# A change to a kernel

A Trainium2 kernel in raw Bass. Each change is traced through the code before it is run; then its result is given, and at the end why.

## The inputs

The reference program's inputs, by name, type and shape:

~~~text
L0_attn_a_x: float32 [2, 1024, 128]
L0_attn_a_w_qkv: float32 [384, 128]
L0_attn_a_w_proj: float32 [128, 128]
L0_attn_a_b_proj: float32 [128]
L0_attn_a_lambda_q1: float32 [4]
L0_attn_a_lambda_k1: float32 [4]
L0_attn_a_lambda_q2: float32 [4]
L0_attn_a_lambda_k2: float32 [4]
L0_attn_a_sub_norm_w: float32 [8]
L0_attn_b_Wq: float32 [128, 128]
L0_attn_b_Wk: float32 [128, 128]
L0_attn_b_Wv: float32 [128, 128]
L0_attn_b_Wo: float32 [128, 128]
L0_attn_b_bo: float32 [128]
L0_ffn_centroids: float32 [64, 128]
L0_ffn_expert_biases: float32 [64]
L0_ffn_Ws_up: float32 [128, 64]
L0_ffn_Ws_down: float32 [64, 128]
L0_ffn_W_up: float32 [64, 128, 64]
L0_ffn_W_down: float32 [64, 64, 128]
~~~

## The kernel

This version passes the check below. Parts that the changes do not touch are left out, as marked.

~~~python
from contextlib import ExitStack
import numpy as np
import concourse.bass as bass
from concourse import mybir
F32 = mybir.dt.float32
F32R = mybir.dt.float32r
BF16 = mybir.dt.bfloat16
ALU = mybir.AluOpType
ACT = mybir.ActivationFunctionType
AX_X = mybir.AxisListType.X
P = 128
BATCH, SEQ, DIM = 2, 1024, 128
NT = BATCH * SEQ // P
TB = SEQ // P
TOK = BATCH * SEQ
BANK = 512
NCH = TOK // BANK
# ... lines 18 to 22 left out
GPB = SUBS // R
NG = BATCH * GPB
# ... lines 25 to 32 left out
QPG = 2 * TB
NQ = NG * QPG
# ... lines 35 to 37 left out
LOOPS = (NQ - BODY) // BODY
# ... lines 39 to 41 left out
SCALE_B = float(1.0 / np.sqrt(HD_B))
S0 = HEADS_B
S1 = SEQ // S0
# ... lines 45 to 51 stand in the diff
        for key in quad_items(g):
            index[key] = len(index)
    return index
def quad_items(g):
    items = []
    if 0 <= g + LEAD < NQ:
        items.append(("max", g + LEAD, 0))
    if (g + 3) % QPG == 0 and 0 <= (g + 3) // QPG < NG:
        items.append(("shift", (g + 3) // QPG))
    if g >= 10 and (g - 10) % TB == 0 and (g - 10) // TB < 2 * NG:
        items.append(("out", (g - 10) // TB // 2, (g - 10) // TB % 2))
    if 0 <= g + LEAD < NQ:
# ... lines 64 to 66 left out
ITEMS_PER_BODY = 2 * BODY + 2 + 4
def ring_order(names):
    return {n: i for i, n in enumerate(names)}
# ... lines 70 to 118 stand in the diff
SIDE_ITEM = ring_order([st for k in SIDE_STEPS for st in SIDE[k] if st[0] in (
    "heads_T", "proj", "x_T", "affinity", "gate_T", "y_T", "gram", "gram_k", "q_k", "energy", "mix_T", "v_mix",
# ... lines 121 to 126 stand in the diff
                 w_q, w_k, w_v, w_o, b_o, cent, e_bias, ws_up, ws_down, w_up, w_down, out):
    ctx = ExitStack()
    with ctx:
        used = {}
        def sb(name, shape, dt=F32, where=ctx):
            used[where] = used.get(where, 0) + int(np.prod(shape[1:])) * (2 if dt == BF16 else 4)
            return where.enter_context(nc.sbuf_tensor(name, shape, dt))
        def sem(name):
            return ctx.enter_context(nc.semaphore(name))
        X = sb("X", [P, NT, DIM])
        XC = sb("XC", [P, NT, DIM])
# ... lines 138 to 144 stand in the diff
        WSDH = sb("WSDH", [P, DIM], F32R); WSDL = sb("WSDL", [P, DIM], F32R)
        SEL = sb("SEL", [P, PAIRS * P], F32R)
        ident = sb("ident", [P, P]); identb = sb("identb", [P, P], BF16)
        WQKV = sb("WQKV", [P, 3, DIM]); WPRJ = sb("WPRJ", [P, DIM]); CENT = sb("CENT", [E, DIM])
        WT = sb("WT", [P, 4, DIM])
        CT = sb("CT", [P, E]); WVT = sb("WVT", [P, DIM])
        T8 = sb("T8", [P, HD_B]); H16 = sb("H16", [P, HEADS_B])
        BLK = sb("BLK", [P, DIM])
        WB = sb("WB", [P, 4, DIM])
        BPROJ = sb("BPROJ", [P, DIM]); BO = sb("BO", [P, DIM]); EBIAS = sb("EBIAS", [P, E])
# ... lines 155 to 162 stand in the diff
        O = XT[:].rearrange("p (g t v) -> p g t v", g=NG, t=TB)
        kept = used[ctx]
        prep = ExitStack()
        RAWU = sb("RAWU", [P, E * F], where=prep); RAWD = sb("RAWD", [P, PAIRS * DIM], where=prep)
        PARTS = sb("PARTS", [P, 3, 2, TOK], BF16, where=prep)
        R1 = XC[:, 0:2 * BANK // DIM, :].rearrange("p t c -> p (t c)").rearrange("p (j n) -> p j n", j=2)
        SELF = SQ
# ... lines 170 to 173 left out
        PR = sb("PR", [P, PRING, R, BANK], where=attn)
        KB = sb("KB", [P, 2, R, SEQ], BF16, where=attn)
        QB = sb("QB", [P, 2, SEQ], BF16, where=attn)
        VG = sb("VG", [P, 2, TB, 2, STRIP], where=attn)
        OTS = sb("OTS", [P, 2, BANK], where=attn)
        SHP = sb("SHP", [P, 2, 3 * R * TB], BF16, where=attn)
        SHT = sb("SHT", [3 * R * TB, 2, P], BF16, where=attn)
        ZERO = sb("ZERO", [P, R * TB], where=attn)
        front = used[attn]
        QA = sb("QA", [P, 2, R, SEQ], BF16, where=attn)
        KA = sb("KA", [P, 2, SEQ], BF16, where=attn)
# ... lines 185 to 192 stand in the diff
        EN = sb("EN", [P, HEADS_B]); en_m = sb("en_m", [P, 1]); en_s = sb("en_s", [P, 1]); en_r = sb("en_r", [P, 1])
        MIXT = sb("MIXT", [P, DIM]); MIX = sb("MIX", [P, DIM]); VMIX = sb("VMIX", [P, BATCH, DIM])
        VP = sb("VP", [P, BATCH, S0, S1]); RT = sb("RT", [P, BATCH, SEQ])
        sb("gap", [P, (front - (used[ctx] - kept)) // 4])
        XH = sb("XH", [P, TOK], F32R); XL = sb("XL", [P, TOK], F32R)
        CWT = sb("CWT", [P, 2, BANK], F32R)
# ... lines 199 to 205 stand in the diff
        mixed_d = nc.dram_tensor("mixed_d", (BATCH, S0, HEADS_B, HD_B, S1), F32, kind="Internal").ap()
        shift_d = nc.dram_tensor("shift_d", (2, 3, R, SEQ), BF16, kind="Internal").ap()
        ld_x, ld_w, ld_mix, ld_exp, ld_b = (sem(n) for n in ("ld_x", "ld_w", "ld_mix", "ld_exp", "ld_b"))
        ident_ok, identb_ok, const_ok, sel_f, sel_r = (sem(n) for n in ("ident_ok", "identb_ok", "const_ok", "sel_f", "sel_r"))
# ... lines 210 to 216 stand in the diff
        w_hi, w_lo = sem("w_hi"), sem("w_lo")
        xb_ok = sem("xb_ok")
        qa_ld = [sem(f"qa_ld{u}") for u in range(2)]
        kb_ld = [sem(f"kb_ld{u}") for u in range(2)]
        m_full, m_free, s_full, p_ready = (sem(n) for n in ("m_full", "m_free", "s_full", "p_ready"))
# ... lines 222 to 231 stand in the diff
        z_full, silu_ok, c_full, hf_ok = (sem(n) for n in ("z_full", "silu_ok", "c_full", "hf_ok"))
        hh_ok, hl_ok, down_ok = sem("hh_ok"), sem("hl_ok"), sem("down_ok")
        y_evac = sem("y_evac")
        blk_ok, en_in, en_exp, mix_in = (sem(n) for n in ("blk_ok", "en_in", "en_exp", "mix_in"))
        mix_w = [sem(f"mix_w{b}") for b in range(BATCH)]
        mix_r = [sem(f"mix_r{b}") for b in range(BATCH)]
        stored = sem("stored")
        block = ctx.enter_context(nc.Block())
        @block.sync
        def _(sp):
# ... lines 242 to 249 left out
            sp.dma_start(EBIAS[:], e_bias.partition_broadcast(P)).then_inc(ld_mix, 16)
# ... lines 251 to 313 left out
            for b in range(BATCH):
                sp.wait_ge(side_free, SIDE_ITEM["v_all", 2 * b + 1] + 1)
# ... lines 316 to 321 left out
            for c in range(NCH):
                sp.wait_ge(side_free, SIDE_ITEM["y_T", NCH + c] + 1)
# ... lines 324 to 326 left out
        def _(pool):
            nsteps = [0]
            def link(ins):
                nsteps[0] += 1
                ins.then_inc(pool_step, 1)
                pool.wait_ge(pool_step, nsteps[0])
            link(nc.gpsimd.memset(ident[:], 0.0))
            nc.gpsimd.affine_select(out=ident[:], in_=ident[:], compare_op=ALU.not_equal, fill=1.0, base=0,
# ... lines 335 to 344 left out
            pool.wait_ge(ident_ok, 1)
            nc.gpsimd.tensor_copy(identb[:], ident[:]).then_inc(identb_ok, 1)
# ... lines 347 to 352 stand in the diff
            pool.wait_ge(sq_ok, 1)
            pool.wait_ge(ve_ok, 1)
            for h in range(2):
# ... lines 356 to 359 left out
                for base in (0, -E):
                    ins = nc.gpsimd.affine_select(out=sel, in_=sel, compare_op=ALU.not_equal, fill=1.0,
                                                  base=base - h * PAIRS, pattern=[[-2, PAIRS // 2], [-1, 2], [0, F]],
# ... lines 363 to 373 left out
            def values(u, g):
                pool.wait_ge(a_free, A_ITEM["va", NCH - 1] + 1)
                nc.gpsimd.tensor_copy(
                    VG[:, u, :, :, 0:VD],
                    VALL[:, bass.ds(g, 1), :, :].rearrange("p o t (h d) -> p (o t) h d", d=VD)).then_inc(v_cp, 1)
            def shift_parts(i, s):
                pool.wait_ge(m_free, i * ITEMS_PER_BODY + (ITEM["max", QPG * s + QPG - 1, 1] + 1))
                u, w = s % 2, R * TB
                nc.gpsimd.tensor_tensor(SHP[:, u, 0:w], NEGMAX[:, u, :], ZERO[:], op=ALU.add).then_inc(sh_split, 1)
                pool.wait_ge(sh_split, i * 8 + (4 * s + 1))
                nc.gpsimd.tensor_tensor(SHR[:], NEGMAX[:, u, :], SHP[:, u, 0:w], op=ALU.subtract).then_inc(sh_split, 1)
                pool.wait_ge(sh_split, i * 8 + (4 * s + 2))
                nc.gpsimd.tensor_tensor(SHP[:, u, w:2 * w], SHR[:], ZERO[:], op=ALU.add).then_inc(sh_split, 1)
                pool.wait_ge(sh_split, i * 8 + (4 * s + 3))
                nc.gpsimd.tensor_tensor(SHP[:, u, 2 * w:3 * w], SHR[:], SHP[:, u, w:2 * w], op=ALU.subtract).then_inc(sh_split, 1)
# ... lines 389 to 397 left out
            shift_parts(0, NG - 1)
            for where in SIDE_STEPS:
                for stage, arg in SIDE[where]:
# ... lines 401 to 406 stand in the diff
                        pool.wait_ge(rms_step, arg + 1)
                        nc.gpsimd.tensor_tensor(
                            XC[:, arg * TB:(arg + 1) * TB, :].rearrange("p t (g v) -> p t g v", v=2 * VD),
                            heads.rearrange("p g t v -> p t g v"),
                            SUBW[:].rearrange("p j v -> p (j v)").unsqueeze(1).unsqueeze(1).to_broadcast([P, TB, GPB, 2 * VD]),
                            op=ALU.mult).then_inc(heads_ok, 1)
                    elif stage == "x_T" and arg[0] == "f":
# ... lines 414 to 419 stand in the diff
                        nc.gpsimd.tensor_tensor(tiles, tiles, BO[:].unsqueeze(1).to_broadcast([P, 4, DIM]), op=ALU.add).then_inc(x_biased, 1)
        @block.scalar
        def _(act):
            def evac(key, dst, src):
                n = A_ITEM[key]
                act.wait_ge(a_full, n + 1)
                nc.scalar.activation(dst, src(n % 4), ACT.Copy).then_inc(a_free, 1)
# ... lines 427 to 429 left out
            nc.scalar.activation(CT[:], PS[:, n % 4, 0:E], ACT.Copy)
            nc.scalar.activation(WVT[:], PS[:, n % 4, E:E + DIM], ACT.Copy).then_inc(a_free, 1)
            act.wait_ge(lam_in, 1)
# ... lines 433 to 440 stand in the diff
                for j in range(2):
                    n, cols = D_ITEM["qk", j, c], slice(c * BANK, (c + 1) * BANK)
                    act.wait_ge(d_full, n + 1)
                    nc.scalar.activation(PARTS[:, 0, j, cols], PS[:, 4 + n % 4, :], ACT.Copy).then_inc(qk_hi, 1)
                    act.wait_ge(qk_r1, n + 1)
                    nc.scalar.activation(PARTS[:, 1, j, cols], R1[:, n % 2, :], ACT.Copy).then_inc(qk_mid, 1)
# ... lines 447 to 452 left out
            for dst, src in ((WUH, RAWU), (WDH, RAWD), (WSUH, RAWSU), (WSDH, RAWSD)):
                nc.scalar.activation(dst[:], src[:], ACT.Copy).then_inc(w_hi, 1)
            for h in range(2):
                act.wait_ge(sel_f, h + 1)
                half = PAIRS // 2 * P
                nc.scalar.activation(SEL[:, h * half:(h + 1) * half], SELF[:].rearrange("p t c -> p (t c)"), ACT.Copy).then_inc(sel_r, 1)
# ... lines 459 to 461 left out
            def exp_quad(i, s):
# ... lines 463 to 465 left out
                for r in range(R):
# ... lines 467 to 469 left out
                    if r == 1 and s >= 9 and (s - 9) % TB == 0:
                        evac_out(i, s)
            def evac_out(i, s):
                g, half = (s - 9) // QPG, (s - 9) // TB % 2
# ... lines 474 to 477 left out
                nc.scalar.activation(OTS[:, half, :], PS[:, 7, :], ACT.Copy).then_inc(o_evac, 1)
            def side_evac(item, dst, src, func=ACT.Copy):
                act.wait_ge(side_full, SIDE_ITEM[item] + 1)
                nc.scalar.activation(dst, src, func).then_inc(side_free, 1)
            def side(where):
                bank = TAIL_BANK if isinstance(where, int) else SIDE_BANK
                for item in SIDE.get(where, ()):
                    stage, arg = item
                    if stage == "rms_squares":
                        act.wait_ge(o_done, 2 * GPB * (arg + 1) + 1)
                        if arg:
                            act.wait_ge(rms_r_ok, arg)
# ... lines 490 to 504 stand in the diff
                        if arg[0] == "b" or arg[1] >= NCH:
                            act.wait_ge(xl_ok, arg[1] % NCH + 1)
                        if arg[0] == "b":
                            nc.scalar.activation(XT[:, cols], PS[:, bank, :], ACT.Copy).then_inc(side_free, 1)
                        else:
                            nc.scalar.activation(XT[:, cols], PS[:, bank, :], ACT.Copy)
                            nc.scalar.activation(XH[:, cols], PS[:, bank, :], ACT.Copy).then_inc(xh_ok, 1)
                            act.wait_ge(xh_ok, arg[1] + 1)
                            act.sem_inc(side_free, 1)
                    elif stage == "affinity":
                        side_evac(item, AFF, PS[:, bank, 0:4 * E].rearrange("p (t e) -> p t e", e=E))
                        act.wait_ge(side_free, SIDE_ITEM[item] + 1)
                        nc.scalar.activation(EX, AFF, ACT.Sigmoid).then_inc(ex_ok, 1)
                    elif stage == "gate_T":
                        side_evac(item, CWT[:, arg % 2, :], PS[:, bank, :])
                    elif stage == "soft_exp":
                        act.wait_ge(en_in, arg + 1)
                        nc.scalar.activation(EN[:], EN[:], ACT.Exp, scale=SCALE_B).then_inc(en_exp, 1)
                    elif stage == "v_all":
# ... lines 524 to 531 left out
            for s in range(NQ - BODY + HEAD_Q, NQ):
                exp_quad(0, s)
                side(s)
# ... lines 535 to 550 stand in the diff
                    act.wait_ge(z_full, g + 1)
# ... lines 552 to 563 stand in the diff
            chunk_sum(2 * NCH - 1)
            side((2 * NCH, 0))
        @block.vector
        def _(dve):
            nsteps = [0]
            def link(ins):
# ... lines 570 to 580 stand in the diff
                nc.vector.tensor_tensor(XC[:], X[:], ln_m[:].unsqueeze(2).to_broadcast([P, NT, DIM]), op=ALU.subtract).then_inc(xc_ok, 1)
# ... lines 582 to 590 stand in the diff
            dve.wait_ge(ident_ok, 1)
            link(nc.vector.tensor_reduce(T8[:], ident[:].rearrange("p (a d) -> p d a", d=HD_B), axis=AX_X, op=ALU.add))
            link(nc.vector.tensor_reduce(H16[:], ident[:].rearrange("p (a d) -> p a d", d=HD_B), axis=AX_X, op=ALU.add))
            nc.vector.tensor_copy(BLK[:].rearrange("p (a d) -> p a d", d=HD_B),
                                  H16[:].unsqueeze(2).to_broadcast([P, HEADS_B, HD_B])).then_inc(blk_ok, 1)
            dve.wait_ge(ld_mix, 16 * 9)
            for j in range(2):
                link(nc.vector.tensor_tensor(lam_p[:, j, :], LAM[:, 2 * j, :], LAM[:, 2 * j + 1, :], op=ALU.mult))
            nc.vector.tensor_reduce(lam_s[:], lam_p[:], axis=AX_X, op=ALU.add).then_inc(lam_in, 1)
            link(nc.vector.tensor_scalar(SUBW[:], SUBW[:], 1.0 - LAMBDA_INIT, None, ALU.mult))
# ... lines 601 to 603 left out
            link(nc.vector.tensor_tensor(neg_lam[:], lam_e[:, 1:2], lam_e[:, 0:1], op=ALU.subtract))
            link(nc.vector.tensor_scalar(neg_lam[:], neg_lam[:], -LAMBDA_INIT, None, ALU.add))
            for c in range(NCH):
                for j in range(2):
                    n, cols = D_ITEM["qk", j, c], slice(c * BANK, (c + 1) * BANK)
                    dve.wait_ge(qk_hi, n + 1)
                    nc.vector.tensor_tensor(R1[:, n % 2, :], PS[:, 4 + n % 4, :], PARTS[:, 0, j, cols], op=ALU.subtract).then_inc(qk_r1, 1)
                    dve.wait_ge(qk_r1, n + 1)
                    dve.wait_ge(qk_mid, n + 1)
                    nc.vector.tensor_tensor(PARTS[:, 2, j, cols], R1[:, n % 2, :], PARTS[:, 1, j, cols], op=ALU.subtract).then_inc(qk_lo, 1)
                    dve.wait_ge(qk_lo, n + 1)
            for n, (dst, src, hi) in enumerate(((WUL, RAWU, WUH), (WDL, RAWD, WDH), (WSUL, RAWSU, WSUH), (WSDL, RAWSD, WSDH))):
                dve.wait_ge(w_hi, n + 1)
                nc.vector.tensor_tensor(dst[:], src[:], hi[:].bitcast(F32), op=ALU.subtract).then_inc(w_lo, 1)
# ... lines 618 to 620 left out
            def max_quad(i, s):
                at = i * ITEMS_PER_BODY
                for key in quad_items(s):
# ... lines 624 to 632 left out
                    elif key[0] == "shift":
# ... lines 634 to 636 left out
                        nc.vector.tensor_copy(SHT[:, ga % 2, :], PS[0:3 * R * TB, e, 0:P // 2].bitcast(BF16)).then_inc(m_free, 1)
                    else:
# ... lines 639 to 643 left out
                        nc.vector.reciprocal(RD[:], rows[:, :, VD]).then_inc(rd_ok, 1)
                        dve.wait_ge(rd_ok, ob + 1)
                        second = RD[:].rearrange("p (m s) -> p m s", s=2)[:, :, 1]
                        nc.vector.tensor_scalar(second, second, neg_lam[:], None, ALU.mult).then_inc(rd_ok, 1)
                        dve.wait_ge(rd_ok, ob + 2)
                        nc.vector.tensor_tensor(TM[:], rows[:, :, 0:VD], RD[:].unsqueeze(2).to_broadcast([P, 4 * R, VD]),
                                                op=ALU.mult).then_inc(m_free, 1)
# ... lines 651 to 653 left out
                        nc.vector.tensor_tensor(dst.rearrange("p o t (h v) -> p (o t) h v", v=VD),
                                                tm[:, :, :, 0, :], tm[:, :, :, 1, :], op=ALU.add).then_inc(o_done, 1)
            for s in range(-LEAD, HEAD_Q):
                max_quad(0, s)
            with dve.Fori(0, LOOPS) as i:
# ... lines 659 to 686 stand in the diff
                            dve.wait_ge(xb_ok, 1)
                        else:
                            dve.wait_ge(x_biased, arg + 1)
                        nc.vector.tensor_tensor(tiles, tiles, PS[:, bank, :], op=ALU.add).then_inc(side_free, 1)
                    elif stage == "y_T":
                        tiles = X[:, 4 * (arg % NCH):4 * (arg % NCH) + 4, :].rearrange("p t c -> p (t c)")
                        nc.vector.tensor_tensor(tiles, tiles, PS[:, bank, :], op=ALU.add).then_inc(side_free, 1)
                    elif stage == "stats":
                        n, c = LN[arg], chunk_of(arg)
                        before = {"f": ("proj", c) if arg[1] < NCH else ("out_b", c), "b": ("y_T", c)}[arg[0]]
                        dve.wait_ge(side_free, SIDE_ITEM[before] + 1)
# ... lines 698 to 701 left out
                            last = nc.vector.bn_aggr(ln_mv[:, n % 2, t, :], ln_st[:, n % 2, t, :])
                        link(last)
# ... lines 704 to 735 stand in the diff
                        nc.vector.tensor_copy(GK[:, arg, :], PS[:, bank, 0:DIM]).then_inc(side_free, 1)
                    elif stage == "q_k":
                        by_head = "p (h d) -> p h d"
                        link(nc.vector.tensor_tensor(QK[:].rearrange(by_head, d=HD_B), PS[:, bank, 0:DIM].rearrange(by_head, d=HD_B),
                                                     T8[:].unsqueeze(1).to_broadcast([P, HEADS_B, HD_B]), op=ALU.mult))
                        nc.vector.tensor_reduce(QKR[:], QK[:].rearrange(by_head, d=HD_B), axis=AX_X, op=ALU.add).then_inc(side_free, 1)
                    elif stage == "energy":
                        link(nc.vector.tensor_reduce(en_m[:], PS[:, bank, 0:HEADS_B], axis=AX_X, op=ALU.max))
                        nc.vector.tensor_scalar(EN[:], PS[:, bank, 0:HEADS_B], en_m[:], None, ALU.subtract).then_inc(side_free, 1)
                        dve.wait_ge(side_free, SIDE_ITEM[item] + 1)
                        dve.sem_inc(en_in, 1)
                    elif stage == "soft_mix":
                        dve.wait_ge(en_exp, arg + 1)
                        link(nc.vector.tensor_reduce(en_s[:], EN[:], axis=AX_X, op=ALU.add))
                        link(nc.vector.reciprocal(en_r[:], en_s[:]))
                        link(nc.vector.tensor_scalar(EN[:], EN[:], en_r[:], None, ALU.mult))
                        nc.vector.tensor_tensor(MIXT[:].rearrange("p (h d) -> p h d", d=HD_B),
                                                EN[:].unsqueeze(2).to_broadcast([P, HEADS_B, HD_B]),
                                                T8[:].unsqueeze(1).to_broadcast([P, HEADS_B, HD_B]), op=ALU.mult).then_inc(mix_in, 1)
                    elif stage == "mix_T":
                        nc.vector.tensor_copy(MIX[:], PS[:, bank, 0:DIM]).then_inc(side_free, 1)
                    elif stage == "v_mix":
                        nc.vector.tensor_copy(VMIX[:, arg, :], PS[:, bank, 0:DIM]).then_inc(side_free, 1)
            for s in range(NQ - BODY + HEAD_Q, NQ + 4):
                max_quad(0, s)
                side(s)
            dve.wait_ge(o_done, 2 * NG + 1)
            for n in range(2 * NCH):
                for j in range(UNITS):
                    g, h = n * UNITS + j, n * PAIRS + j
# ... lines 766 to 775 stand in the diff
                    side((n, j))
            low(2 * NCH * UNITS - 1)
            side((2 * NCH, 0))
        @block.tensor
        def _(pe):
            mm = nc.tensor.matmul
# ... lines 782 to 786 left out
            def transposes(tiles):
                def put(n):
                    for j, t in enumerate(tiles):
                        last = nc.tensor.transpose(PS[:, n, j * P:j * P + t.shape[0]], t, ident[0:t.shape[0], 0:t.shape[0]])
# ... lines 791 to 796 left out
            def centroids(n):
                nc.tensor.transpose(PS[:, n, 0:E], CENT[:], ident[0:E, 0:E])
                return nc.tensor.transpose(PS[:, n, E:E + DIM], WB[:, 2, :], ident[:])
            ring("centT", A_ITEM, a_full, a_free, centroids)
            for c in range(NCH):
                pe.wait_ge(xn_ok, c + 1)
                ring(("xT", c), A_ITEM, a_full, a_free, transposes([XC[:, 4 * c + j, :] for j in range(4)]))
            def chunk(w, c):
                return lambda n: mm(PS[:, n, :], w, XT[:, c * BANK:(c + 1) * BANK], start=True, stop=True)
# ... lines 806 to 857 left out
            def weighted_values(i, s):
# ... lines 859 to 861 left out
                if q == 0:
                    pe.wait_ge(v_cp, i * 2 + s // QPG + 1)
                if mt == 0 and s:
                    pe.wait_ge(o_evac, i * 4 + s // TB)
# ... lines 866 to 880 left out
            def side(where):
                bank = TAIL_BANK if isinstance(where, int) else SIDE_BANK
                for item in SIDE.get(where, ()):
# ... lines 884 to 886 left out
                    if SIDE_ITEM[item]:
                        pe.wait_ge(side_free, SIDE_ITEM[item])
                    else:
                        pe.wait_ge(m_free, ITEM["max", NQ - 1, 1] + 1)
                    if stage == "heads_T":
                        pe.wait_ge(heads_ok, arg // 2 + 1)
# ... lines 893 to 895 left out
                    elif stage == "x_T":
                        c = chunk_of(arg)
                        pe.wait_ge(ln_xn, LN[arg] + 1)
# ... lines 899 to 903 left out
                    elif stage == "gate_T":
                        pe.wait_ge(ch_ok, arg + 1)
                        last = transposes([CH[:, j, :] for j in range(4)])(bank)
                    elif stage == "y_T":
                        pe.wait_ge(y_evac, arg + 1)
# ... lines 909 to 923 left out
                    elif stage == "v_mix":
                        last = mm(PS[:, bank, 0:DIM], WVT[:], MIX[:], start=True, stop=True)
                    elif stage == "v_all":
                        last = chunk(VMIX[:, arg // 2, :], arg)(bank)
                    elif stage == "out_b":
# ... lines 929 to 941 left out
            for s in range(NQ - BODY + HEAD_Q, NQ):
# ... lines 943 to 945 left out
            weighted_values(0, NQ - 1)
            for s in range(NQ, NQ + 4):
                quad(0, s, False)
            def split3(dst, ah, al, bh, bl, first, last):
                mm(dst, ah, bh, start=first, stop=False)
                mm(dst, ah, bl, start=False, stop=False)
                return mm(dst, al, bh, start=False, stop=last)
            def up(n, j):
                g, h, cols = n * UNITS + j, n * PAIRS + j, slice(n % NCH * BANK, (n % NCH + 1) * BANK)
                wh, wl = (WUH[:, j * P:(j + 1) * P], WUL[:, j * P:(j + 1) * P]) if j < PAIRS else (WSUH[:], WSUL[:])
                if g >= 3:
# ... lines 957 to 973 stand in the diff
                pe.wait_ge(xl_ok, n + 1)
                pe.wait_ge(side_free, SIDE_ITEM["gate_T", n] + 1)
# ... lines 976 to 983 stand in the diff
_INS = ["L0_attn_a_x", "L0_attn_a_w_qkv", "L0_attn_a_w_proj", "L0_attn_a_b_proj", "L0_attn_a_lambda_q1",
        "L0_attn_a_lambda_k1", "L0_attn_a_lambda_q2", "L0_attn_a_lambda_k2", "L0_attn_a_sub_norm_w",
# ... lines 986 to 988 left out
def kernel(**inputs):
# ... lines 990 to 995 left out
    for name in _INS:
        a = _np.ascontiguousarray(inputs[name])
        arrays[f"in_{name}_dram"] = a
        args.append(nc.dram_tensor(f"in_{name}_dram", a.shape, _mybir.dt.from_np(a.dtype), kind="ExternalInput").ap())
    for i, (shape, dtype) in enumerate(_OUTS):
        dt = _mybir.dt.from_np(_np.dtype(dtype))
        args.append(nc.dram_tensor(f"out_{i}_dram", shape, dt, kind="ExternalOutput").ap())
# ... lines 1003 to 1005 left out
~~~

## The check

Each version is built for the chip and then run in the instruction-level simulator with its race detector on. The run must end, and the outputs must be finite and agree with the reference within bounds. A version can fail by a data race, a semaphore race, a deadlock, NaN or inf, wrong values, a read of memory that it has not written, or a refusal by the build. The simulator fills memory that was never written with NaN and refuses most reads of bytes that still belong to an earlier tile.

## Change 1, to the kernel above

~~~diff
--- before.py
+++ after.py
@@ -45,7 +45,8 @@
 E, F, TOPK = 64, 64, 8
 PAIRS = E // 2
 UNITS = PAIRS + 1
-LAG = 3
+LAG = 4
+HPLACES = LAG + 1
 def max_pass_items():
     index = {}
     for g in range(-LEAD, NQ + 4):
@@ -70,49 +71,48 @@
 A_ITEM = ring_order(["wT", "centT"] + [("xT", c) for c in range(NCH)] + [("va", c) for c in range(NCH)])
 D_ITEM = ring_order([("qk", j, c) for c in range(NCH) for j in range(2)])
 SIDE = {
-    NQ - 19: [("rms_squares", 0)], NQ - 18: [("rms_sums", 0), ("rms_root", 0), ("rms_scale", 0)],
-    NQ - 14: [("heads_T", 0)], NQ - 13: [("proj", 0), ("stats", ("f", 0))],
-    NQ - 12: [("root", ("f", 0)), ("norm", ("f", 0))], NQ - 10: [("x_T", ("f", 0))],
-    NQ - 8: [("affinity", 0), ("top", 0)], NQ - 6: [("gate", 0)], NQ - 3: [("gate_T", 0)],
-    (0, 2): [("rms_squares", 1)], (0, 3): [("heads_T", 1), ("rms_sums", 1)], (0, 4): [("rms_root", 1)],
-    (0, 5): [("proj", 1), ("stats", ("f", 1))], (0, 6): [("root", ("f", 1)), ("rms_scale", 1)],
-    (0, 8): [("norm", ("f", 1))], (0, 11): [("x_T", ("f", 1))], (0, 14): [("affinity", 1)], (0, 15): [("top", 1)],
-    (0, 18): [("gate", 1)], (0, 23): [("gate_T", 1)],
+    NQ - 19: [("rms_squares", 0)], NQ - 18: [("rms_scale", 0)],
+    NQ - 14: [("heads_T", 0)], NQ - 13: [("proj", 0), ("stats", ("f", 0)), ("norm", ("f", 0))],
+    NQ - 11: [("x_T", ("f", 0))], NQ - 9: [("affinity", 0), ("top", 0)], NQ - 8: [("sum", 0)], NQ - 5: [("gate_T", 0)],
+    (0, 3): [("rms_squares", 1)], (0, 4): [("heads_T", 1), ("rms_scale", 1)],
+    (0, 6): [("proj", 1)], (0, 7): [("stats", ("f", 1))],
+    (0, 9): [("norm", ("f", 1))], (0, 12): [("x_T", ("f", 1))], (0, 15): [("affinity", 1)], (0, 17): [("top", 1)],
+    (0, 20): [("sum", 1)], (0, 24): [("gate_T", 1)],
 }
 for n in (1, 2, 4):
-    c = n - 1
     SIDE.update({
         (n, 1): [("heads_T", n + 1)] if n < NCH else [],
         (n, 3): [("proj", n + 1)] if n < NCH else [],
         (n, 4): [("stats", ("f", n + 1))],
-        (n, 6): [("y_T", n - 1)],
-        (n, 8): [("stats", ("b", c))],
-        (n, 9): [("root", ("f", n + 1)), ("root", ("b", c))],
-        (n, 10): [("norm", ("f", n + 1))], (n, 11): [("norm", ("b", c))],
-        (n, 13): [("x_T", ("f", n + 1))], (n, 15): [("x_T", ("b", c))],
-        (n, 17): [("affinity", n + 1)], (n, 18): [("top", n + 1)], (n, 20): [("gate", n + 1)],
-        (n, 25): [("gate_T", n + 1)],
+        (n, 6): [("norm", ("f", n + 1))],
+        (n, 8): [("y_T", n - 1)],
+        (n, 9): [("stats", ("b", n - 1))],
+        (n, 10): [("x_T", ("f", n + 1))],
+        (n, 11): [("norm", ("b", n - 1))],
+        (n, 13): [("affinity", n + 1)], (n, 15): [("x_T", ("b", n - 1)), ("top", n + 1)],
+        (n, 18): [("sum", n + 1)], (n, 22): [("gate_T", n + 1)],
     })
 for n, b in ((2, 0), (4, 1)):
     SIDE.update({
-        (n, 19): [("gram", b)], (n, 21): [("gram_k", b)], (n, 23): [("q_k", b)], (n, 26): [("energy", b)],
-        (n, 27): [("soft_exp", b)], (n, 28): [("soft_mix", b)],
-        (n, 30): [("mix_T", b)], (n, 32): [("v_mix", b)],
-        (n + 1, 2): [("v_all", 2 * b)], (n + 1, 3): [("v_all", 2 * b + 1)],
-        (n + 1, 6): [("y_T", n)],
-        (n + 1, 11): [("out_b", 2 * b)], (n + 1, 12): [("out_b", 2 * b + 1), ("stats", ("f", 2 * b + NCH))],
-        (n + 1, 13): ([("stats", ("b", 2))] if b == 0 else []),
-        (n + 1, 14): [("root", ("f", 2 * b + NCH))] + ([("root", ("b", 2))] if b == 0 else []),
-        (n + 1, 15): [("norm", ("f", 2 * b + NCH))], (n + 1, 16): ([("norm", ("b", 2))] if b == 0 else []),
-        (n + 1, 17): [("x_T", ("f", 2 * b + NCH))], (n + 1, 19): ([("x_T", ("b", 2))] if b == 0 else []),
-        (n + 1, 20): [("affinity", 2 * b + NCH)], (n + 1, 21): [("top", 2 * b + NCH)],
-        (n + 1, 22): [("gate", 2 * b + NCH)], (n + 1, 27): [("gate_T", 2 * b + NCH)],
+        (n, 17): [("gram", b)], (n, 19): [("gram_k", b)], (n, 21): [("q_k", b)], (n, 24): [("energy", b)],
+        (n, 25): [("soft_exp", b)], (n, 26): [("soft_mix", b)],
+        (n, 28): [("mix_T", b)], (n, 30): [("v_mix", b)],
+        (n + 1, 0): [("v_all", 2 * b)], (n + 1, 1): [("v_all", 2 * b + 1)],
+        (n + 1, 7): [("y_T", n)],
+        (n + 1, 10): [("out_b", 2 * b)], (n + 1, 11): [("stats", ("f", 2 * b + NCH))],
+        (n + 1, 12): [("out_b", 2 * b + 1)],
+        (n + 1, 13): [("norm", ("f", 2 * b + NCH))],
+        (n + 1, 15): [("x_T", ("f", 2 * b + NCH))] + ([("stats", ("b", 2))] if b == 0 else []),
+        (n + 1, 17): [("norm", ("b", 2))] if b == 0 else [],
+        (n + 1, 18): [("affinity", 2 * b + NCH)],
+        (n + 1, 20): [("top", 2 * b + NCH)] + ([("x_T", ("b", 2))] if b == 0 else []),
+        (n + 1, 22): [("sum", 2 * b + NCH)], (n + 1, 26): [("gate_T", 2 * b + NCH)],
     })
 SIDE.update({
-    (6, 1): [("stats", ("f", 7))], (6, 2): [("root", ("f", 7))], (6, 3): [("norm", ("f", 7))],
-    (6, 5): [("x_T", ("f", 7))], (6, 6): [("y_T", 5)],
-    (6, 9): [("affinity", 7)], (6, 10): [("top", 7)], (6, 14): [("gate", 7)], (6, 20): [("gate_T", 7)],
-    (7, 6): [("y_T", 6)],
+    (6, 1): [("stats", ("f", 7))], (6, 3): [("norm", ("f", 7))],
+    (6, 6): [("x_T", ("f", 7))], (6, 8): [("y_T", 5)],
+    (6, 10): [("affinity", 7)], (6, 12): [("top", 7)], (6, 15): [("sum", 7)], (6, 20): [("gate_T", 7)],
+    (7, 8): [("y_T", 6)],
     (8, 0): [("y_T", 7)],
 })
 SIDE_STEPS = sorted([k for k in SIDE if isinstance(k, int)]) + sorted([k for k in SIDE if not isinstance(k, int)])
@@ -121,6 +121,7 @@
     "v_all", "out_b")])
 LN = ring_order([st[1] for k in SIDE_STEPS for st in SIDE[k] if st[0] == "stats"])
 TAIL_BANK, SIDE_BANK = 1, 7
+DOWN_BANK = 6
 def chunk_of(key):
     return key[1] % NCH
 def hybrid_layer(nc, x, w_qkv, w_proj, b_proj, lam_q1, lam_k1, lam_q2, lam_k2, sub_w,
@@ -138,7 +139,7 @@
         SQ = sb("SQ", [P, NT, DIM])
         XT = sb("XT", [P, TOK])
         ln_s = sb("ln_s", [P, NT]); ln_m = sb("ln_m", [P, NT]); ln_v = sb("ln_v", [P, NT])
-        ln_sd = sb("ln_sd", [P, NT]); ln_r = sb("ln_r", [P, NT]); ln_t = sb("ln_t", [P, NT])
+        ln_r = sb("ln_r", [P, NT]); ln_t = sb("ln_t", [P, NT])
         WUH = sb("WUH", [P, E * F], F32R); WUL = sb("WUL", [P, E * F], F32R)
         WDH = sb("WDH", [P, PAIRS * DIM], F32R); WDL = sb("WDL", [P, PAIRS * DIM], F32R)
         WSUH = sb("WSUH", [P, P], F32R); WSUL = sb("WSUL", [P, P], F32R)
@@ -155,8 +156,9 @@
         SUBW = sb("SUBW", [P, 2, VD])
         LAM = sb("LAM", [P, 4, HD_A]); lam_p = sb("lam_p", [P, 2, HD_A]); lam_s = sb("lam_s", [P, 2])
         ln_st = sb("ln_st", [P, 2, 4, 6]); ln_mv = sb("ln_mv", [P, 2, 4, 2]); ln_ve = sb("ln_ve", [P, 2, 4])
-        ln_root = sb("ln_root", [P, 2, 4]); ln_inv = sb("ln_inv", [P, 2, 4]); ln_tmp = sb("ln_tmp", [P, 2, 4])
+        ln_inv = sb("ln_inv", [P, 2, 4]); ln_tmp = sb("ln_tmp", [P, 2, 4])
         rms_r = sb("rms_r", [P, TB * GPB * 2])
+        POWER = sb("POWER", [P, 1])
         top8 = sb("top8", [P, 4, TOPK]); wsum = sb("wsum", [P, 4]); wrec = sb("wrec", [P, 4])
         lam_e = sb("lam_e", [P, 2]); neg_lam = sb("neg_lam", [P, 1])
         VALL = XC[:].rearrange("p t c -> p (t c)").rearrange("p (g t v) -> p g t v", g=NG, t=TB)
@@ -185,8 +187,8 @@
         NEGMAX = sb("NEGMAX", [P, 2, R * TB], where=attn); SHR = sb("SHR", [P, R * TB], where=attn)
         RD = sb("RD", [P, 4 * R], where=attn); TM = sb("TM", [P, 4 * R, VD], where=attn)
         attn.close()
-        SI = sb("SI", [P, 3, BANK]); HF = sb("HF", [P, 3, BANK])
-        HH = sb("HH", [P, 3, BANK], F32R); HL = sb("HL", [P, 3, BANK], F32R)
+        SI = sb("SI", [P, 3, BANK]); HF = sb("HF", [P, HPLACES, BANK])
+        HH = sb("HH", [P, HPLACES, BANK], F32R); HL = sb("HL", [P, HPLACES, BANK], F32R)
         YS = sb("YS", [P, BANK])
         GRAM = sb("GRAM", [P, BATCH, DIM]); GK = sb("GK", [P, BATCH, DIM])
         QK = sb("QK", [P, DIM]); QKR = sb("QKR", [P, HEADS_B])
@@ -199,7 +201,7 @@
         HSQ, CH = SQ[:, 0:TB, :], SQ[:, TB:TB + 4, :]
         AFF, BI, EX, BR = (SQ[:, j:j + 2, :].rearrange("p t c -> p (t c)").rearrange("p (t e) -> p t e", e=E)
                            for j in (TB + 4, TB + 6, 0, 2))
-        rms_s, rms_sd, rms_t = (SQ[:, TB + 4 + j, :] for j in range(3))
+        rms_s, rms_t = (SQ[:, TB + 4 + j, :] for j in range(2))
         PS = ctx.enter_context(nc.psum_tensor("PS", [P, 8, BANK], F32))
         q_stack = nc.dram_tensor("q_stack", (NG, R, STRIP, SEQ), BF16, kind="Internal").ap()
         k_stack = nc.dram_tensor("k_stack", (NG, R, STRIP, SEQ), BF16, kind="Internal").ap()
@@ -210,7 +212,8 @@
         a_full, a_free, d_full, d_free = (sem(n) for n in ("a_full", "a_free", "d_full", "d_free"))
         dve_step = sem("dve_step")
         pool_step = sem("pool_step")
-        xc_ok, sq_ok, ve_ok, sd_ok, xn_ok = (sem(n) for n in ("xc_ok", "sq_ok", "ve_ok", "sd_ok", "xn_ok"))
+        xc_ok, sq_ok, ve_ok, xn_ok = (sem(n) for n in ("xc_ok", "sq_ok", "ve_ok", "xn_ok"))
+        lnr_ok = sem("lnr_ok")
         lam_in, lam_exp = sem("lam_in"), sem("lam_exp")
         qk_hi, qk_r1, qk_mid, qk_lo = (sem(n) for n in ("qk_hi", "qk_r1", "qk_mid", "qk_lo"))
         st_w = [sem(f"st_w{b}") for b in range(BATCH)]
@@ -222,10 +225,11 @@
         av_done, o_evac, o_done, v_cp = (sem(n) for n in ("av_done", "o_evac", "o_done", "v_cp"))
         rd_ok, zeroed = sem("rd_ok"), sem("zeroed")
         sh_split, sh_w, sh_r = sem("sh_split"), sem("sh_w"), sem("sh_r")
-        rms_sq, rms_var, rms_sd_ok, rms_r_ok, rms_step, heads_ok = (
-            sem(n) for n in ("rms_sq", "rms_var", "rms_sd_ok", "rms_r_ok", "rms_step", "heads_ok"))
+        rms_sq, rms_var, rms_r_ok, rms_step, heads_ok = (
+            sem(n) for n in ("rms_sq", "rms_var", "rms_r_ok", "rms_step", "heads_ok"))
         side_full, side_free = sem("side_full"), sem("side_free")
-        ln_var, ln_std, ln_xn = sem("ln_var"), sem("ln_std"), sem("ln_xn")
+        ln_var, ln_r_ok, ln_xn = sem("ln_var"), sem("ln_r_ok"), sem("ln_xn")
+        bi_ok, top_ok, picked, wrec_ok, route_step = (sem(n) for n in ("bi_ok", "top_ok", "picked", "wrec_ok", "route_step"))
         x_biased = sem("x_biased")
         xh_ok, xl_ok = sem("xh_ok"), sem("xl_ok")
         ex_ok, ch_ok = sem("ex_ok"), sem("ch_ok")
@@ -347,6 +351,15 @@
             nc.gpsimd.memset(ZEROS[:], 0.0).then_inc(const_ok, 1)
             nc.gpsimd.memset(ONES[:], 1.0).then_inc(const_ok, 1)
             nc.gpsimd.memset(QA[:].bitcast(F32), 0.0).then_inc(zeroed, 1)
+            def root_inverse(r, t, v, done):
+                link(nc.gpsimd.tensor_tensor(r, v, POWER[:].to_broadcast(list(v.shape)), op=ALU.pow))
+                link(nc.gpsimd.tensor_tensor(t, r, r, op=ALU.mult))
+                link(nc.gpsimd.tensor_tensor(t, t, v, op=ALU.mult))
+                link(nc.gpsimd.tensor_scalar(t, t, -0.5, 1.5, ALU.mult, ALU.add))
+                nc.gpsimd.tensor_tensor(r, r, t, op=ALU.mult).then_inc(done, 1)
+            link(nc.gpsimd.memset(POWER[:], -0.5))
+            pool.wait_ge(ve_ok, 1)
+            root_inverse(ln_r[:], ln_t[:], ln_v[:], lnr_ok)
             pool.wait_ge(ld_mix, 16 * 9)
             pool.wait_ge(xc_ok, 1)
             nc.gpsimd.tensor_tensor(X[:], X[:], BPROJ[:].unsqueeze(1).to_broadcast([P, NT, DIM]), op=ALU.add).then_inc(xb_ok, 1)
@@ -401,6 +414,9 @@
                     if stage == "rms_scale":
                         heads = O[:, arg * GPB:(arg + 1) * GPB, :, :]
                         flat = heads.rearrange("p g t (h v) -> p (g t h) v", v=VD)
+                        pool.wait_ge(rms_var, arg + 1)
+                        root_inverse(rms_r[:], rms_t, rms_s, rms_r_ok)
+                        pool.wait_ge(v_cp, NG)
                         pool.wait_ge(rms_r_ok, arg + 1)
                         nc.gpsimd.tensor_tensor(flat, flat, rms_r[:].unsqueeze(2).to_broadcast([P, TB * GPB * 2, VD]),
                                                 op=ALU.mult).then_inc(rms_step, 1)
@@ -414,6 +430,24 @@
                         cols = slice(chunk_of(arg) * BANK, (chunk_of(arg) + 1) * BANK)
                         pool.wait_ge(xh_ok, arg[1] + 1)
                         nc.gpsimd.tensor_tensor(XL[:, cols], XT[:, cols], XH[:, cols].bitcast(F32), op=ALU.subtract).then_inc(xl_ok, 1)
+                    elif stage == "stats":
+                        n = LN[arg]
+                        pool.wait_ge(ln_var, n + 1)
+                        root_inverse(ln_inv[:, n % 2, :], ln_tmp[:, n % 2, :], ln_ve[:, n % 2, :], ln_r_ok)
+                    elif stage == "affinity":
+                        pool.wait_ge(side_free, SIDE_ITEM["affinity", arg] + 1)
+                        nc.gpsimd.tensor_tensor(BI, AFF, EBIAS[:].unsqueeze(1).to_broadcast([P, 4, E]), op=ALU.add).then_inc(bi_ok, 1)
+                    elif stage == "top":
+                        pool.wait_ge(top_ok, arg + 1)
+                        pool.wait_ge(ex_ok, arg + 1)
+                        nc.gpsimd.tensor_tensor(EX, EX, BR, op=ALU.mult).then_inc(picked, 1)
+                    elif stage == "sum":
+                        pool.wait_ge(wrec_ok, arg + 1)
+                        nc.gpsimd.tensor_tensor(EX, EX, wrec[:].unsqueeze(2).to_broadcast([P, 4, E]), op=ALU.mult).then_inc(route_step, 1)
+                        pool.wait_ge(route_step, 2 * arg + 1)
+                        nc.gpsimd.tensor_copy(CH[:, :, 0:E].bitcast(F32R), EX).then_inc(route_step, 1)
+                        pool.wait_ge(route_step, 2 * arg + 2)
+                        nc.gpsimd.tensor_tensor(CH[:, :, E:2 * E], EX, CH[:, :, 0:E], op=ALU.subtract).then_inc(ch_ok, 1)
                     elif stage == "x_T":
                         tiles = X[:, 4 * arg[1]:4 * arg[1] + 4, :]
                         pool.wait_ge(ln_xn, LN[arg] + 1)
@@ -433,8 +467,6 @@
             nc.scalar.activation(lam_e[:], lam_s[:], ACT.Exp).then_inc(lam_exp, 1)
             act.wait_ge(xc_ok, 1)
             nc.scalar.activation(SQ[:], XC[:], ACT.Square).then_inc(sq_ok, 1)
-            act.wait_ge(ve_ok, 1)
-            nc.scalar.activation(ln_sd[:], ln_v[:], ACT.Sqrt).then_inc(sd_ok, 1)
             for c in range(NCH):
                 evac(("xT", c), XT[:, c * BANK:(c + 1) * BANK], lambda n: PS[:, n, :])
             for c in range(NCH):
@@ -490,15 +522,8 @@
                         nc.scalar.activation(HSQ.rearrange("p t c -> p (t c)"),
                                              O[:, arg * GPB:(arg + 1) * GPB, :, :].rearrange("p g t v -> p (g t v)"),
                                              ACT.Square).then_inc(rms_sq, 1)
-                    elif stage == "rms_root":
-                        act.wait_ge(rms_var, arg + 1)
-                        nc.scalar.activation(rms_sd, rms_s, ACT.Sqrt).then_inc(rms_sd_ok, 1)
                     elif stage == "heads_T":
                         side_evac(item, XT[:, arg * BANK:(arg + 1) * BANK], PS[:, bank, :])
-                    elif stage == "root":
-                        n = LN[arg]
-                        act.wait_ge(ln_var, n + 1)
-                        nc.scalar.activation(ln_root[:, n % 2, :], ln_ve[:, n % 2, :], ACT.Sqrt).then_inc(ln_std, 1)
                     elif stage == "x_T":
                         cols = slice(chunk_of(arg) * BANK, (chunk_of(arg) + 1) * BANK)
                         act.wait_ge(side_full, SIDE_ITEM[item] + 1)
@@ -535,16 +560,16 @@
             evac_out(0, NQ + 1)
             def high(g):
                 n, j = divmod(g, UNITS)
-                if g >= 3:
-                    act.wait_ge(down_ok, g - 2)
+                if g >= HPLACES:
+                    act.wait_ge(down_ok, g - HPLACES + 1)
                 if j < PAIRS:
                     act.wait_ge(hf_ok, n * PAIRS + j + 1)
                 else:
                     act.wait_ge(silu_ok, g + 1)
-                nc.scalar.activation(HH[:, j % 3, :], HF[:, j % 3, :], ACT.Copy).then_inc(hh_ok, 1)
+                nc.scalar.activation(HH[:, g % HPLACES, :], HF[:, g % HPLACES, :], ACT.Copy).then_inc(hh_ok, 1)
             def chunk_sum(n):
                 act.wait_ge(down_ok, (n + 1) * UNITS)
-                nc.scalar.activation(YS[:], PS[:, 5 + n % 2, :], ACT.Copy).then_inc(y_evac, 1)
+                nc.scalar.activation(YS[:], PS[:, DOWN_BANK, :], ACT.Copy).then_inc(y_evac, 1)
             for n in range(2 * NCH):
                 for j in range(UNITS):
                     g = n * UNITS + j
@@ -552,12 +577,12 @@
                     if j < PAIRS and g >= 3 and j != 2:
                         act.wait_ge(hf_ok, n * PAIRS + j - 2 if j >= 3 else (n - 1) * PAIRS + 31 + j)
                     if j == PAIRS:
-                        act.wait_ge(hl_ok, g - 2)
-                        act.wait_ge(hh_ok, g - 2)
-                    nc.scalar.activation((SI if j < PAIRS else HF)[:, j % 3, :], PS[:, j % 3, :], ACT.Silu).then_inc(silu_ok, 1)
+                        act.wait_ge(hl_ok, g - HPLACES + 1)
+                        act.wait_ge(hh_ok, g - HPLACES + 1)
+                    nc.scalar.activation(SI[:, j % 3, :] if j < PAIRS else HF[:, g % HPLACES, :], PS[:, j % 3, :], ACT.Silu).then_inc(silu_ok, 1)
                     if g:
                         high(g - 1)
-                    if n and j == 4:
+                    if n and j == LAG:
                         chunk_sum(n - 1)
                     side((n, j))
             high(2 * NCH * UNITS - 1)
@@ -570,11 +595,6 @@
                 nsteps[0] += 1
                 ins.then_inc(dve_step, 1)
                 dve.wait_ge(dve_step, nsteps[0])
-            def newton(r, t, v):
-                link(nc.vector.tensor_tensor(t, r, r, op=ALU.mult))
-                link(nc.vector.tensor_tensor(t, t, v, op=ALU.mult))
-                link(nc.vector.tensor_scalar(t, t, -0.5, 1.5, ALU.mult, ALU.add))
-                link(nc.vector.tensor_tensor(r, r, t, op=ALU.mult))
             def layernorm():
                 link(nc.vector.tensor_reduce(ln_s[:], X[:], axis=AX_X, op=ALU.add))
                 link(nc.vector.tensor_scalar(ln_m[:], ln_s[:], 1.0 / DIM, None, ALU.mult))
@@ -582,9 +602,7 @@
                 dve.wait_ge(sq_ok, 1)
                 link(nc.vector.tensor_reduce(ln_s[:], SQ[:], axis=AX_X, op=ALU.add))
                 nc.vector.tensor_scalar(ln_v[:], ln_s[:], 1.0 / DIM, LN_EPS, ALU.mult, ALU.add).then_inc(ve_ok, 1)
-                dve.wait_ge(sd_ok, 1)
-                link(nc.vector.reciprocal(ln_r[:], ln_sd[:]))
-                newton(ln_r[:], ln_t[:], ln_v[:])
+                dve.wait_ge(lnr_ok, 1)
                 for c in range(NCH):
                     t = XC[:, 4 * c:4 * c + 4, :]
                     nc.vector.tensor_tensor(t, t, ln_r[:, 4 * c:4 * c + 4].unsqueeze(2).to_broadcast([P, 4, DIM]), op=ALU.mult).then_inc(xn_ok, 1)
@@ -659,28 +677,22 @@
                 for s in range(HEAD_Q, HEAD_Q + BODY):
                     max_quad(i, s)
             def low(g):
-                if g >= 3:
-                    dve.wait_ge(down_ok, g - 2)
+                if g >= HPLACES:
+                    dve.wait_ge(down_ok, g - HPLACES + 1)
                 dve.wait_ge(hh_ok, g + 1)
-                j = g % UNITS
-                nc.vector.tensor_tensor(HL[:, j % 3, :], HF[:, j % 3, :], HH[:, j % 3, :].bitcast(F32), op=ALU.subtract).then_inc(hl_ok, 1)
+                place = g % HPLACES
+                nc.vector.tensor_tensor(HL[:, place, :], HF[:, place, :], HH[:, place, :].bitcast(F32), op=ALU.subtract).then_inc(hl_ok, 1)
             def side(where):
                 bank = TAIL_BANK if isinstance(where, int) else SIDE_BANK
                 for item in SIDE.get(where, ()):
                     stage, arg = item
                     if item in SIDE_ITEM and stage in ("proj", "out_b", "y_T", "gram", "gram_k", "q_k", "energy", "mix_T", "v_mix"):
                         dve.wait_ge(side_full, SIDE_ITEM[item] + 1)
-                    if stage == "rms_sums":
+                    if stage == "rms_scale":
                         dve.wait_ge(rms_sq, arg + 1)
                         link(nc.vector.tensor_reduce(rms_s, HSQ.rearrange("p t c -> p (t c)").rearrange("p (m v) -> p m v", v=VD),
                                                      axis=AX_X, op=ALU.add))
                         nc.vector.tensor_scalar(rms_s, rms_s, 1.0 / VD, EPS_A, ALU.mult, ALU.add).then_inc(rms_var, 1)
-                    elif stage == "rms_scale":
-                        dve.wait_ge(rms_sd_ok, arg + 1)
-                        link(nc.vector.reciprocal(rms_r[:], rms_sd))
-                        newton(rms_r[:], rms_t, rms_s)
-                        dve.wait_ge(v_cp, NG)
-                        dve.sem_inc(rms_r_ok, 1)
                     elif stage in ("proj", "out_b"):
                         tiles = X[:, 4 * arg:4 * arg + 4, :].rearrange("p t c -> p (t c)")
                         if stage == "proj":
@@ -704,32 +716,25 @@
                         nc.vector.tensor_scalar(ln_ve[:, n % 2, :], ln_mv[:, n % 2, :, 1], LN_EPS, None, ALU.add).then_inc(ln_var, 1)
                     elif stage == "norm":
                         n, c = LN[arg], chunk_of(arg)
-                        dve.wait_ge(ln_std, n + 1)
-                        link(nc.vector.reciprocal(ln_inv[:, n % 2, :], ln_root[:, n % 2, :]))
-                        newton(ln_inv[:, n % 2, :], ln_tmp[:, n % 2, :], ln_ve[:, n % 2, :])
+                        dve.wait_ge(ln_r_ok, n + 1)
                         for t in range(4):
                             last = nc.vector.tensor_scalar(XC[:, 4 * c + t, :], X[:, 4 * c + t, :], ln_mv[:, n % 2, t, 0:1],
                                                            ln_inv[:, n % 2, t:t + 1], ALU.subtract, ALU.mult)
                         last.then_inc(ln_xn, 1)
                     elif stage == "top":
-                        dve.wait_ge(side_free, SIDE_ITEM["affinity", arg] + 1)
-                        link(nc.vector.tensor_tensor(BI, AFF, EBIAS[:].unsqueeze(1).to_broadcast([P, 4, E]), op=ALU.add))
+                        dve.wait_ge(bi_ok, arg + 1)
                         for t in range(4):
                             last = nc.vector.max(top8[:, t, :], BI[:, t, :])
                         link(last)
                         for t in range(4):
                             last = nc.vector.match_replace(BR[:, t, :], top8[:, t, :], BI[:, t, :], -3.0e38)
                         link(last)
-                        link(nc.vector.tensor_tensor(BR, BR, BI, op=ALU.not_equal))
-                    elif stage == "gate":
-                        dve.wait_ge(ex_ok, arg + 1)
-                        link(nc.vector.tensor_tensor(EX, EX, BR, op=ALU.mult))
+                        nc.vector.tensor_tensor(BR, BR, BI, op=ALU.not_equal).then_inc(top_ok, 1)
+                    elif stage == "sum":
+                        dve.wait_ge(picked, arg + 1)
                         link(nc.vector.tensor_reduce(wsum[:], EX, axis=AX_X, op=ALU.add))
                         link(nc.vector.tensor_scalar(wsum[:], wsum[:], 1e-8, None, ALU.add))
-                        link(nc.vector.reciprocal(wrec[:], wsum[:]))
-                        link(nc.vector.tensor_tensor(EX, EX, wrec[:].unsqueeze(2).to_broadcast([P, 4, E]), op=ALU.mult))
-                        link(nc.vector.tensor_copy(CH[:, :, 0:E].bitcast(F32R), EX))
-                        nc.vector.tensor_tensor(CH[:, :, E:2 * E], EX, CH[:, :, 0:E], op=ALU.subtract).then_inc(ch_ok, 1)
+                        nc.vector.reciprocal(wrec[:], wsum[:]).then_inc(wrec_ok, 1)
                     elif stage == "gram":
                         nc.vector.tensor_copy(GRAM[:, arg, :], PS[:, bank, 0:DIM]).then_inc(side_free, 1)
                     elif stage == "gram_k":
@@ -766,10 +771,10 @@
                     if j < PAIRS:
                         dve.wait_ge(silu_ok, g + 1)
                         dve.wait_ge(c_full, h + 1)
-                        if g >= 3:
-                            dve.wait_ge(hh_ok, g - 2)
-                            dve.wait_ge(hl_ok, g - 2)
-                        nc.vector.tensor_tensor(HF[:, j % 3, :], SI[:, j % 3, :], PS[:, 3 + j % 2, :], op=ALU.mult).then_inc(hf_ok, 1)
+                        if g >= HPLACES:
+                            dve.wait_ge(hh_ok, g - HPLACES + 1)
+                            dve.wait_ge(hl_ok, g - HPLACES + 1)
+                        nc.vector.tensor_tensor(HF[:, g % HPLACES, :], SI[:, j % 3, :], PS[:, 3 + h % 3, :], op=ALU.mult).then_inc(hf_ok, 1)
                     if g:
                         dve.wait_ge(hf_ok, n * PAIRS + j if j <= PAIRS else n * PAIRS)
                         low(g - 1)
@@ -957,17 +962,17 @@
                     pe.wait_ge(silu_ok, g - 2)
                 split3(PS[:, j % 3, :], wh, wl, XH[:, cols], XL[:, cols], True, True).then_inc(z_full, 1)
                 if j < PAIRS:
-                    if h >= 2:
-                        pe.wait_ge(hf_ok, h - 1)
-                    mm(PS[:, 3 + j % 2, :], SEL[:, j * P:(j + 1) * P], CWT[:, n % 2, :], start=True, stop=True).then_inc(c_full, 1)
+                    if h >= 3:
+                        pe.wait_ge(hf_ok, h - 2)
+                    mm(PS[:, 3 + h % 3, :], SEL[:, j * P:(j + 1) * P], CWT[:, n % 2, :], start=True, stop=True).then_inc(c_full, 1)
             def down(g):
                 n, j = divmod(g, UNITS)
                 wh, wl = (WDH[:, j * DIM:(j + 1) * DIM], WDL[:, j * DIM:(j + 1) * DIM]) if j < PAIRS else (WSDH[:], WSDL[:])
-                if j == 0 and n >= 2:
-                    pe.wait_ge(y_evac, n - 1)
+                if j == 0 and n:
+                    pe.wait_ge(y_evac, n)
                 pe.wait_ge(hh_ok, g + 1)
                 pe.wait_ge(hl_ok, g + 1)
-                split3(PS[:, 5 + n % 2, :], wh, wl, HH[:, j % 3, :], HL[:, j % 3, :], j == 0, j == UNITS - 1).then_inc(down_ok, 1)
+                split3(PS[:, DOWN_BANK, :], wh, wl, HH[:, g % HPLACES, :], HL[:, g % HPLACES, :], j == 0, j == UNITS - 1).then_inc(down_ok, 1)
             pe.wait_ge(m_free, len(ITEM))
             pe.wait_ge(o_evac, 2 * NG)
             for n in range(2 * NCH):
@@ -976,8 +981,9 @@
                 for j in range(UNITS):
                     up(n, j)
                     side((n, j))
-                    if n * UNITS + j >= LAG:
-                        down(n * UNITS + j - LAG)
+                    for g in ([n * UNITS + j - LAG] if j > LAG + 1 or (n and j < LAG) else
+                              [n * UNITS, n * UNITS + 1] if j == LAG + 1 else []):
+                        down(g)
             for g in range(2 * NCH * UNITS - LAG, 2 * NCH * UNITS):
                 down(g)
             side((2 * NCH, 0))
~~~

### Trace

1. Diff inventory.
 - LAG 3→4, HPLACES=5.
 - SIDE is rescheduled; "root", "rms_root", "rms_sums" and "gate" go, "sum" appears.
 - DOWN_BANK=6.
 - ln_sd, ln_root and rms_sd go; POWER [P,1] comes; rms_t moves to SQ[:,13].
 - HF, HH and HL grow from 3 to 5 places.
 - Semaphores lnr_ok, ln_r_ok, bi_ok, top_ok, picked, wrec_ok and route_step appear.
 - Pool gains root_inverse and part of the routing; ACT loses Sqrt; DVE loses newton.
 - Silu, high, low, up and down use g % 5; c banks become 3+h%3; one down bank replaces two.

2. Space. HF+HH+HL grow by 3·2·2048 = 12288 bytes. They sit before `gap`, sized `(front - (used[ctx] - kept)) // 4`. Can it go negative? With R=4, STRIP=32, HEADS_B=16 and VD=8 inferred from printed shapes, the new sum is SI 6144 + 30720 + YS 2048 + GRAM/GK 2048 + QK/QKR 576 + EN group 76 + MIXT/MIX 1024 + VMIX 1024 + VP/RT 16384 = 60044. `front` is KB 16384 + QB 4096 + VG 4096 + OTS 4096 + SHP/SHT/ZERO 1024 = 29696, plus 8192·PRING. PRING=3 gives 54272 (negative gap); PRING=4 gives 62464 (gap 2420). The old sum 47756 needs PRING of at least 3. PRING's line is left out, so this stays open. A positive gap leaves the total unchanged: XH still starts at `front`, and XH+XL+CWT = 20480 equals QA+KA.

3. First layernorm. DVE writes ln_v and raises ve_ok; Pool waits ve_ok, runs linked steps and raises lnr_ok; DVE waits lnr_ok before using ln_r. Does Pool reach this before the SELF loop, whose ACT copies come after the xT evacuations that need xn_ok? The block stands before `for h in range(2)`, so no cycle. POWER's memset is linked ahead of its read. The broadcast shapes [P,16], [P,128], [P,4] match v. All operands are SBUF, which GpSimd may touch. Whether its tensor_tensor takes `ALU.pow`, the Trainium skill does not say; no printed line refuses it.

4. RMS. DVE reduces HSQ into rms_s and raises rms_var; Pool waits for it, raises rms_r_ok, and waits rms_r_ok before the multiply. The removed v_cp wait is now on Pool. rms_s and rms_t alias AFF (SQ 12:14). For arg 1, were AFF's chunk-0 readers done? DVE `sum` waited picked, which Pool raised after bi_ok's instruction and after ex_ok. HSQ at (0,3) overlays EX and BR: ACT's gate_T 0 evacuation depended on ch_ok, so Pool is finished. In the other direction, affinity 1 writes AFF at (0,15) only after norm f1, which needs Pool's stats at (0,7), behind its rms_r_ok wait. Ordered.

5. LN rotation. Stats order: f0, f1, f2 (1,4), b0 (1,9), f3, b1, f4 (3,11), b2 (3,15), f5 (4,4), b3 (4,9), f6, f7. Norm order is the same: f4 (3,13), b2 (3,17). Two places n%2 suffice: DVE norm n-2 waited ln_r_ok and precedes stats n, whose linked steps precede ln_var. Each stats follows its producer: b2 follows y_T 2 (3,7), f7 follows out_b 3 (5,12).

6. Routing on Pool. BI is written after side_free of affinity; DVE top waits bi_ok. Pool `top` waits top_ok and ex_ok before EX*BR. DVE sums after picked; Pool waits wrec_ok, then route_step 2a+1 and 2a+2. Overwrites: BI of chunk a+1 follows Pool's own wait for top_ok; BR follows DVE's picked wait; EX and CH follow gate_T a, whose side_free the later affinity needs. gate_T 1 is (0,24) and affinity 2 (1,13); gate_T 4 (3,26), affinity 5 (4,13). Closed. EBIAS loads under the ld_mix count that Pool also waits for.

7. XT, XC and SIDE keys. n=1,2,4 and n+1=3,5 do not collide; the additional keys 17,19,21,24,25,26,28,30 miss 15,18,22. Gram 0 (2,17) has x_T b0 (1,15) and b1 (2,15). v_all 0,1 at (3,0),(3,1) read XT before x_T f4 (3,15). Gram 1 (4,17) has b2 (3,20) and b3 (4,15); v_all 2,3 precede x_T f6 (5,15). Earlier out_b keeps its x_biased wait: b0 and b1 are biased at (1,15), (2,15). x_T f0 at NQ-11 overlays QA, yet the first PE side item waits m_free for the last max.

8. H places. HF[g%5] previously held g-5; the writers wait hh_ok and hl_ok ≥ g-4, exactly high and low of g-5. At g=5 the wait is 1. For j=32 ACT makes the same waits. HH and HL writes wait down_ok ≥ g-4, so down(g-5) is done. Last g=263: value 259, slot 3, earlier user 258. Closed.

9. PSUM. z banks 0-2 keep silu_ok g-2. c bank 3+h%3: h=3 waits hf_ok 1, h=32 waits 30, meaning h=29 was read; DVE reads the same index. Bank 5 has left the down path, bank 7 is side. SI waits still cover j-3 and the chunk edge: n=1, j=0 waits 31.

10. Down schedule. n=0: j 0..4 none, j=5 gives 0 and 1, j=6 gives 2, j=32 gives 28. n=1: j 0..3 give 29..32, j=4 none, j=5 gives 33, 34. The tail gives 260..263. None repeats or is lost. Does down(33)'s `pe.wait_ge(y_evac, 1)` lock? ACT's chunk_sum(0) at (1,4) waits down_ok 33, which PE issues at (1,3). At (1,4) high(36) waits down_ok 32, also available. At (1,6), high(38) waits down_ok 34, issued by PE at (1,5). No cycle. Bank 6 is read only between down(32) completing and down(33) starting, so no collision.

11. YS. y_T n-1 at (n,8) precedes chunk_sum(n), whose down_ok comes after it on PE; the Trainium skill states matmuls complete in program order. y_T 2 at (3,7) follows chunk_sum(2) at (3,4). The last one, (8,0), follows the final downs and ACT's chunk_sum(7). Closed.

12. Weighing. No missing wait or count appears. The riskiest new access is the single down bank, closed by `pe.wait_ge(y_evac, n)` together with chunk_sum at j == LAG. What remains is a build question: a negative gap under PRING=3, or `ALU.pow` on Pool; neither is shown by a printed line. The forecast is a pass, with a build refusal as second choice.

Verdict before the run: it passes the check (chance of passing: 72 in 100).

### Result

The version passed the check.

## Why change 1 passed

A near version read memory that it had not written, or went out of bounds:

~~~text
RuntimeError: Attempt to read data for sbuf tensor ln_inv (id: 46) accessed memory that's uninitialized
~~~

From that version to this one:

~~~diff
--- before.py
+++ after.py
@@ -717,4 +717,5 @@
                     elif stage == "norm":
                         n, c = LN[arg], chunk_of(arg)
+                        dve.wait_ge(ln_r_ok, n + 1)
                         for t in range(4):
                             last = nc.vector.tensor_scalar(XC[:, 4 * c + t, :], X[:, 4 * c + t, :], ln_mv[:, n % 2, t, 0:1],
~~~

The place that the near version breaks is the handoff of `ln_inv`, now computed on Pool and read on DVE. At `NQ - 13` the list holds `("stats", ("f", 0))` and then `("norm", ("f", 0))`, so DVE raises `ln_var` and goes straight on to the norm. Pool has only then been released into `root_inverse`: four linked instructions and a final multiply that raises `ln_r_ok`.

`dve.wait_ge(ln_r_ok, n + 1)` holds DVE until that last multiply has completed. Each stats raises the semaphore once, in `LN` order, so value n + 1 means that place n % 2 holds the finished inverse root.

The near version differs by this line alone. Its message, a read of uninitialized `ln_inv`, is what the line prevents. The message names no instruction; likely it is the norm for n = 0, reading place 0 before Pool's `pow` wrote it.

The rule comes from the code together with the Trainium skill: engines run their own streams and only a semaphore orders one behind another. What the unguarded read would return on a chip was not run.

The trace in hindsight. The forecast was right. Step 5 decided it for the place the near version broke: it names DVE's `ln_r_ok` wait, though only as the guard for reusing the two places, and does not say that the first read also rests on it. Step 12 ranked the down bank as riskiest; the near version's run shows only the `ln_inv` wait to be needed. Recounted: 12 stats, `HPLACES` wait 259 for g = 263, sums 60044 and 47756, down order 28, 29..32, 33 and 34. One detail is false: step 1 says that Silu and `up` use g % 5, but `up` touches no H place (it writes banks `j % 3` and `3 + h % 3`), and Silu uses `g % HPLACES` only for j == PAIRS and `SI[:, j % 3, :]` otherwise; steps 8 and 9 have the indices right, so the forecast did not rest on it. Step 2 rested on the left-out `PRING` line and step 3 on an unstated rule for `ALU.pow` on Pool; the result settles both for the build and simulator, not the chip.

To carry over. When a computation moves to another engine and the consumer's old semaphore goes away, check that the consumer waits on the new chain's last instruction, first where producer and consumer stages share one schedule step.
